# A change to a kernel

A Trainium2 kernel in raw Bass. Each change is traced through the code before it is run; then its result is given, and at the end why.

## The kernel

This version passes the check below. Parts that the changes do not touch are left out, as marked.

~~~python
import concourse.bass as bass
from concourse import mybir
from contextlib import ExitStack
from math import sqrt
def build_program(nc, x, gn_weight, gn_bias, qkv_weight, out_weight, out_bias, Wk, bk, Wq, bq, Wv, bv, Wr, br,
                  router_w, router_b, ln_g, ln_b, W1, b1, W2, b2, out):
    f32, f32r = mybir.dt.float32, mybir.dt.float32r
    i32, u32 = mybir.dt.int32, mybir.dt.uint32
    ALU, ACT, AX = mybir.AluOpType, mybir.ActivationFunctionType, mybir.AxisListType.X
    B, C, H_, W_ = x.shape
    L = H_ * W_
    P = 128
    J = L // P
    HALF = 512
    HEADS0, HD = 4, 32
    PAIRS = HEADS0 // 2
    UNITS = B * PAIRS
    QT, KT = L // P, L // P
# ... lines 19 to 21 left out
    E, D, HID = W1.shape
    HC = HID // P
    TILES = (2 * L + E * (P - 1)) // P
    NT = B * TILES
    NB = 3
    EPS = 1e-5
    STORE_LAG = 9
    GROUPS = J // 2
# ... lines 30 to 36 stand in the diff
    ctx = ExitStack()
    with ctx:
        base = nc.sbuf_base
        room = [0]
        ctx.enter_context(nc.sbuf_tensor("slab", [P, 208 * 1024 - 512], mybir.dt.uint8))
        start = (base + 31) // 32 * 32
        def at(name, shape, dt, offset):
            size = 4
            for n in shape[1:]:
                size *= n
            return nc.alloc_sbuf_tensor_at(name, list(shape), dt, offset=start + offset), offset + size
        def sb(name, shape, dt=f32):
            t, end = at(name, shape, dt, room[0])
            room[0] = (end + 31) // 32 * 32
            return t
# ... lines 52 to 58 stand in the diff
        vcol = sb("vcol", [P, 5 + 2 * E])
        bqv = sb("bqv", [P, 2, P])
        rw = sb("rw", [P, E])
        rb = sb("rb", [P, E])
        ident = sb("ident", [P, P])
# ... lines 64 to 71 left out
        X = sb("X", [P, B, L])
        xn = sb("xn", [P, B, L])
        t2 = sb("t2", [P, B, J, P])
        X2 = sb("X2", [P, B, J, P])
        probs = sb("probs", [P, 3, 2 * HALF])
        vT = sb("vT", [P, B, KT, C])
        attn = sb("attn", [P, B, L])
        wrow = attn[:, 0, :].rearrange("p (j c) -> p j c", j=8)
        gn_row, vrow = attn[0:2, 1, 0:P], attn[0:3 + 2 * E, 1, P:2 * P]
# ... lines 81 to 86 stand in the diff
        QV, o = at("QV", [P, J, 2, P], f32, hl_at)
        QT_sb, o = at("QT_sb", [P, L], f32, o)
        F, o = at("F", [P, J, P], f32, o)
        assert o <= stack_at
# ... lines 91 to 96 left out
        XR, o = at("XR", [P, NB, P], f32, stack_at)
        XTT, o = at("XTT", [P, NB, P], f32, o)
        H1, o = at("H1", [P, NB, HID], f32, o)
        G, o = at("G", [P, NB, HID], f32, o)
        GT, o = at("GT", [P, 2, HC, P], f32, o)
        Y, o = at("Y", [P, NB, D], f32, o)
        YG, o = at("YG", [P, B, 2 * J, D], f32, o)
        OUT, o = at("OUT", [P, B, L], f32, o)
        assert o <= stack_at + 2 * B * HEADS0 * L * 4
        gst = sb("gst", [P, B, 2, 6])
        gmv = sb("gmv", [P, B, 2])
        gtmp = sb("gtmp", [P, B, 4])
        ve = sb("ve", [P, 2 + 3 * B, J])
# ... lines 110 to 117 stand in the diff
        sums = X2[0:64, 1, J // 2:, :].rearrange("p j c -> p (j c)")
        assert TILES * D // 2 <= (J + J // 2) * P
        rec16 = sb("rec16", [64, HALF // 32])
        kneg = sb("kneg", [P, 2])
# ... lines 122 to 136 left out
        assert start + room[0] <= nc.sbuf_usable_end
        ps = ctx.enter_context(nc.psum_tensor("ps", [P, 8 * HALF], f32))
        def bank(i, n=1):
            return ps[:, i * HALF:(i + n) * HALF]
        ld_x = [sem(f"ld_x{b}") for b in range(B)]
        ld_wqkv, ld_w, ld_gn, ld_vec, ld_rows = sem("ld_wqkv"), sem("ld_w"), sem("ld_gn"), sem("ld_vec"), sem("ld_rows")
# ... lines 143 to 148 stand in the diff
        gathered = [[sem(f"gathered{b}_{g}") for g in range(J // 2)] for b in range(B)]
        x_in = [sem(f"x_in{i}") for i in range(NB)]
        y_out = [sem(f"y_out{i}") for i in range(NB)]
        stored = sem("stored")
        dve_chain, pool_chain = sem("dve_chain"), sem("pool_chain")
        ident_ready, consts_ready = sem("ident_ready"), sem("consts_ready")
        wT_ready, wT_sb = sem("wT_ready"), sem("wT_sb")
        vcol_ready, vcol_sb = sem("vcol_ready"), sem("vcol_sb")
        gn_in, gn_out = sem("gn_in"), sem("gn_out")
        var_ready, rstd_ready = sem("var_ready"), sem("rstd_ready")
        xn_ready, resid_ready = sem("xn_ready"), sem("resid_ready")
        qkv_ready, hi_ready, qk_split, v_sb = sem("qkv_ready"), sem("hi_ready"), sem("qk_split"), sem("v_sb")
        slot_ready, slot_used = sem("slot_ready"), sem("slot_used")
        mhl_ready, mrow_ready = sem("mhl_ready"), sem("mrow_ready")
        st_ready, exp_done, pv_done, o_used = sem("st_ready"), sem("exp_done"), sem("pv_done"), sem("o_used")
        proj_ready, t_sb, F_ready = sem("proj_ready"), sem("t_sb"), sem("F_ready")
        keys_ready, kneg_ready, ek_ready = sem("keys_ready"), sem("kneg_ready"), sem("ek_ready")
        qv_ready, qv_sb = sem("qv_ready"), sem("qv_sb")
        ekT_ready, ekT_sb = sem("ekT_ready"), sem("ekT_sb")
        qsub_ready, qexp_ready, qn_ready = sem("qsub_ready"), sem("qexp_ready"), sem("qn_ready")
        ctx_ready, ct_sb, m1_ready, m1_sb = sem("ctx_ready"), sem("ct_sb"), sem("m1_ready"), sem("m1_sb")
        qT_ready, qT_sb, att_ready, n2_ready = sem("qT_ready"), sem("qT_sb"), sem("att_ready"), sem("n2_ready")
        n2T_ready, n2T_sb, lg_ready = sem("n2T_ready"), sem("n2T_sb"), sem("lg_ready")
        lsub_ready, lexp_ready = sem("lsub_ready"), sem("lexp_ready")
        mask_ready, cum_ready, slots_ready, tab_ready = sem("mask_ready"), sem("cum_ready"), sem("slots_ready"), sem("tab_ready")
        x2_ready = sem("x2_ready")
        xT_ready, xT_sb, h_ready, h_sb = sem("xT_ready"), sem("xT_sb"), sem("h_ready"), sem("h_sb")
        g_ready, gT_ready, gT_sb = sem("g_ready"), sem("gT_ready"), sem("gT_sb")
        y_ready, y_sb = sem("y_ready"), sem("y_sb")
        mix_ready, outT_ready, out_sb = sem("mix_ready"), sem("outT_ready"), sem("out_sb")
        def head(u, hd):
            return 2 * (u % PAIRS) + hd
# ... lines 181 to 187 left out
        LAST = NT + 3
        assert LOOP_FROM - 3 >= TILES
        order = [(k, i) for k in range(2 * UNITS) for i in range(RING - 1)]
        for k in range(2 * UNITS):
# ... lines 192 to 198 stand in the diff
        LAYER1_AT = {BEGIN_LAYER1: "residual", 34: "project", 35: "tokens_stats", 37: "tokens", 40: "keys",
                     41: "keys_exp", 42: "query_value0", 43: "query_value1", 45: "keyT", 46: "queries_exp",
                     47: "queries queries_scaled context", 48: "fold", 49: "queryT", 50: "queryT_sb",
                     51: "attend stats", 53: "norm stats2", 55: "tokenT", 56: "tokenT_sb", 57: "logits",
# ... lines 203 to 207 left out
        def run_parts(parts, where, step, b):
            for name in where.get(step, "").split():
                for part in parts.get(name, []):
                    part(b)
# ... lines 212 to 220 left out
        def is_tile(t):
            return 0 <= t < NT
        def stack_loads(u, hd):
            b, n = u // PAIRS, head(u, hd)
# ... lines 225 to 230 stand in the diff
            sp.dma_start(X[:, 0, :], x[0].rearrange("c h w -> c (h w)")).then_inc(ld_x[0], 16)
            for i, v in enumerate((gn_weight, gn_bias)):
                sp.dma_start(gn_row[i:i + 1, :], v.rearrange("(a c) -> a c", a=1)).then_inc(ld_gn, 16)
            sp.dma_start(X[:, 1, :], x[1].rearrange("c h w -> c (h w)")).then_inc(ld_x[1], 16)
            for i, v in enumerate((out_bias, bk, br)):
                sp.dma_start(vrow[i:i + 1, :], v.rearrange("(a c) -> a c", a=1)).then_inc(ld_vec, 16)
            for i, v in enumerate((ln_g, ln_b)):
                sp.dma_start(vrow[3 + i * E:3 + (i + 1) * E, :], v).then_inc(ld_vec, 16)
            sp.dma_start(bqv[:, 0, :], bq.rearrange("(a c) -> a c", a=1).broadcast_to([P, P])).then_inc(ld_rows, 16)
            sp.dma_start(bqv[:, 1, :], bv.rearrange("(a c) -> a c", a=1).broadcast_to([P, P])).then_inc(ld_rows, 16)
            sp.dma_start(rb[:, :], router_b.rearrange("(a c) -> a c", a=1).broadcast_to([P, E])).then_inc(ld_rows, 16)
            sp.dma_start(rw[:, :], router_w).then_inc(ld_rows, 16)
            sp.wait_ge(consts_ready, 1)
            sp.dma_start(Ks[SPLIT:STACK, :, :, :].bitcast(f32).rearrange("s b n (t q) -> s (b n t) q", q=P),
                         ones[:, :]).then_inc(ones_in, 16)
            def stacks(u):
                b = u // PAIRS
                sp.wait_ge(hi_ready, 2 * b + 2)
                sp.wait_ge(qk_split, 2 * b + 2)
                for hd in range(2):
                    for dst, src in stack_loads(u, hd)[0:SP_LOADS if u == 0 and hd else None]:
                        sp.dma_start(dst, src).then_inc(stack_in[u], 16)
            def max_rows(u, qh):
                b, k = u // PAIRS, 2 * u + qh
                sp.wait_ge(mrow_ready, k + 1)
                for hd in range(2):
                    dst = Qs[SPLIT:STACK, b, head(u, hd), qh * HALF:(qh + 1) * HALF]
                    sp.dma_start(dst.bitcast(f32).rearrange("s (t q) -> s t q", t=QH),
                                 mrow[hd * 2 * QH:(hd + 1) * 2 * QH, :].bitcast(f32)).then_inc(mrow_in[k], 16)
            stacks(0)
            stacks(1)
            max_rows(0, 0)
            stacks(2)
            stacks(3)
            for u in range(PAIRS, UNITS):
# ... lines 266 to 280 stand in the diff
                    p = s % NB
                    if s >= NB:
                        sp.wait_ge(xT_ready, t - NB + 1)
                    sp.dma_start(XR[:, p, :], xs[bass.ts(t, P), :]).then_inc(x_in[p], 16)
                if is_tile(s - STORE_LAG):
                    p = (s - STORE_LAG) % NB
                    sp.wait_ge(y_sb, t - STORE_LAG + 1)
                    sp.dma_start(ys[bass.ts(t - STORE_LAG, P), :], Y[:, p, :]).then_inc(y_out[p], 16)
            for b in range(B):
                sp.wait_ge(scattered[b], 16 * 2 * J)
# ... lines 291 to 295 left out
                with sp.Fori(0, turns) as turn:
# ... lines 297 to 302 left out
            for b in range(B):
                sp.wait_ge(out_sb, GROUPS * (b + 1))
                sp.dma_start(out[b].rearrange("c h w -> c (h w)"), OUT[:, b, :]).then_inc(stored, 16)
            sp.wait_ge(stored, 16 * B)
        @block.gpsimd
        def _(pool):
            chain = [0]
            def link(ins):
                chain[0] += 1
                ins.then_inc(pool_chain, 1)
                pool.wait_ge(pool_chain, chain[0])
            def select(t, pattern, base_, mult, op, fill):
                link(nc.gpsimd.affine_select(out=t, in_=t, compare_op=op, fill=fill, base=base_, pattern=pattern,
                                             channel_multiplier=mult))
            link(nc.gpsimd.memset(ident[:, :], 0.0))
            select(ident[:, :], [[-1, P]], 0, 1, ALU.not_equal, 1.0)
# ... lines 319 to 329 left out
                nc.gpsimd.tensor_tensor(rstd[:, i, 0:n], ve[:, i, 0:n], minus_half[:, 0:n], ALU.pow).then_inc(rstd_ready, 1)
            rsqrt(0)
            rsqrt(1)
            pool.wait_ge(hi_ready, 2)
# ... lines 334 to 339 stand in the diff
                nc.gpsimd.tensor_scalar(X[:, b, :], X[:, b, :], vcol[:, 2:3], None, ALU.add).then_inc(resid_ready, 1)
            blocks(bmask, 1.0, HK)
            link(nc.gpsimd.memset(upper[:, :], 1.0))
            select(upper[:, :], [[1, P]], 0, -1, ALU.is_gt, 0.0)
# ... lines 344 to 349 left out
            per = TILES * D // 2
            zeros = X2[:, :, :, :].rearrange("p b j d -> p (b j d)")[:, 0:per]
            link(nc.gpsimd.memset(zeros, 0.0))
            pool.wait_ge(mhl_ready, 1)
# ... lines 354 to 384 left out
        def _(act):
            for n in range(HEADS0):
                src = qkv_weight[n * SPLIT:(n + 1) * SPLIT, :].rearrange("(s i) c -> i s c", s=3)
                act.dma_start(wrow[n * HD:(n + 1) * HD, 0:3, :], src).then_inc(ld_wqkv, 16)
            for n, w in enumerate((out_weight, Wq, Wv, Wk, Wr)):
                act.dma_start(wrow[:, 3 + n, :], w).then_inc(ld_w, 16)
            act.wait_ge(wT_ready, 1)
            nc.scalar.activation(wT[:, 0:3, :], ps[:, 0:3 * P].rearrange("p (j c) -> p j c", j=3),
                                 ACT.Copy).then_inc(wT_sb, 1)
            def split(b):
                act.wait_ge(qkv_ready, 3 * b + 1)
# ... lines 396 to 403 stand in the diff
                if s >= 3:
                    act.wait_ge(pv_done, s - 2)
                nc.scalar.activation(probs[:, s % 3, :], bank(2 + 2 * (s % 2), 2), ACT.Exp).then_inc(exp_done, 1)
            def a_tokens(b):
                act.wait_ge(proj_ready, b + 1)
                nc.scalar.activation(t2[:, b, :, :].rearrange("p j c -> p (j c)"), bank(2 * b, 2),
                                     ACT.Copy).then_inc(t_sb, 1)
            def a_key_exp(b):
                act.wait_ge(kneg_ready, b + 1)
                nc.scalar.activation(EK, bank(0, 2), ACT.Exp, bias=kneg[:, 1:2],
                                     accum_out=ksum[:, 0:1]).then_inc(ek_ready, 1)
            def a_keyT(b):
                act.wait_ge(ekT_ready, b + 1)
                nc.scalar.activation(xn[:, 1, :], bank(0, 2), ACT.Copy).then_inc(ekT_sb, 1)
# ... lines 418 to 421 left out
            def a_queryT(b):
                act.wait_ge(qT_ready, b + 1)
                nc.scalar.activation(QT_sb[:, :], bank(0, 2), ACT.Copy).then_inc(qT_sb, 1)
            def a_tokenT(b):
                act.wait_ge(n2T_ready, b + 1)
                nc.scalar.activation(QT_sb[:, :], bank(0, 2), ACT.Copy).then_inc(n2T_sb, 1)
            def a_route(b):
                act.wait_ge(lsub_ready, b + 1)
                nc.scalar.activation(lg[:, :, :], lg[:, :, :], ACT.Exp).then_inc(lexp_ready, 1)
# ... lines 431 to 443 stand in the diff
                n = s + STRIDE * turn
                if is_tile(s):
                    p = s % NB
                    act.wait_ge(h_sb, n + 1)
# ... lines 448 to 450 left out
                if is_tile(s - 2):
# ... lines 452 to 455 left out
                    nc.scalar.activation(GT[:, p, :, :].rearrange("p c t -> p (c t)"), bank(4 + p),
                                         ACT.Copy).then_inc(gT_sb, 1)
            expert_steps(act, expert_step, layer1)
            for b in range(B):
                v = OUT[:, b, :].rearrange("c (d j) -> c d j", j=J)
                for g in range(GROUPS):
                    k = GROUPS * b + g
                    act.wait_ge(outT_ready, k + 1)
                    nc.scalar.activation(v[:, :, 2 * g:2 * g + 2],
                                         bank(k % 2)[:, 0:2 * P].rearrange("c (j d) -> c d j", j=2),
                                         ACT.Copy).then_inc(out_sb, 1)
        @block.tensor
        def _(pe):
            pe.wait_ge(ident_ready, 1)
            pe.wait_ge(ld_gn, 16 * 2)
            nc.tensor.transpose(ps[:, 2 * HALF:2 * HALF + 2], gn_row, ident[0:2, 0:2]).then_inc(vcol_ready, 1)
            pe.wait_ge(ld_wqkv, 16 * HEADS0)
            for j in range(3):
                last = nc.tensor.transpose(ps[:, j * P:(j + 1) * P], wrow[:, j, :], ident[:, :])
            last.then_inc(wT_ready, 1)
            def weight_transposes():
# ... lines 477 to 479 left out
                for j in range(5):
                    nc.tensor.transpose(ps[:, j * P:(j + 1) * P], wrow[:, 3 + j, :], ident[:, :])
                n = 3 + 2 * E
                nc.tensor.transpose(ps[:, 5 * P:5 * P + n], vrow, ident[0:n, 0:n]).then_inc(wT_ready, 1)
            def group_stats(b, i):
# ... lines 485 to 487 left out
                src = gmv[:, b, 0:1] if i == 0 else gtmp[:, b, 1:2]
                nc.tensor.matmul(bank(GN_BANK[b])[:, i:i + 1], gmat[:, :], src,
                                 start=True, stop=True).then_inc(gn_out, 1)
            def queries_keys(b):
                pe.wait_ge(xn_ready, b + 1)
                if b == 0:
                    pe.wait_ge(wT_sb, 1)
# ... lines 495 to 500 stand in the diff
                    last.then_inc(qkv_ready, 1)
            def values_of(b):
                if b == 0:
# ... lines 504 to 506 left out
                for t in range(KT):
                    last = nc.tensor.matmul(ps[:, 2 * HALF + t * P:2 * HALF + (t + 1) * P],
                                            xn[:, b, t * P:(t + 1) * P], wT[:, 2, :], start=True, stop=True)
                last.then_inc(qkv_ready, 1)
            def max_slot(g):
                k, i = order[g]
                u, qh = k // 2, k % 2
                b = u // PAIRS
                if i == 0 and qh == 0:
                    if u == 0:
                        pe.wait_ge(stack_in[u], 16 * (6 + SP_LOADS))
# ... lines 518 to 538 stand in the diff
                if kt == 0 and hd == 0:
                    pe.wait_ge(mrow_in[2 * u + qh], 16 * 2)
                if s >= 2 and hd == 0:
                    pe.wait_ge(exp_done, s - 1)
                elif hd == 0:
# ... lines 544 to 549 stand in the diff
                if hd:
                    last.then_inc(st_ready, 1)
            def values(u, step, hd):
                s = u * STEPS + step
                b, qh, kt = u // PAIRS, step // KT, step % KT
                o = 2 * u + qh
                if hd == 0:
# ... lines 557 to 559 left out
                n = head(u, hd)
                for i, w in ((hd, vT[:, b, kt, n * HD:(n + 1) * HD]), (2 + hd, ones[:, 0:HD])):
                    last = nc.tensor.matmul(bank(6 + o % 2)[i * HD:(i + 1) * HD, :], w,
                                            probs[:, s % 3, hd * HALF:(hd + 1) * HALF],
                                            start=kt == 0, stop=kt == KT - 1)
                if hd:
                    last.then_inc(pv_done, 1)
            def t_residual(b):
                pe.wait_ge(resid_ready, b + 1)
                if b == 0:
                    pe.wait_ge(slot_used, SLOTS)
                else:
                    pe.wait_ge(exp_done, UNITS * STEPS - 1)
                for j in range(J):
                    nc.tensor.matmul(bank(2 * b, 2)[:, j * P:(j + 1) * P], X[:, b, j::J], ident[:, :],
                                     start=j % 4 == 0, stop=False)
            def t_project(b):
                pe.wait_ge(o_used, 4 * b + 4)
                for j in range(J):
                    last = nc.tensor.matmul(bank(2 * b, 2)[:, j * P:(j + 1) * P], attn[:, b, j::J], wT[:, 3, :],
                                            start=False, stop=j % 4 == 3)
                last.then_inc(proj_ready, 1)
            def t_keys(b):
# ... lines 583 to 585 left out
                for h in range(2):
                    last = nc.tensor.matmul(bank(h), wT[:, 6, :], F[:, 4 * h:4 * h + 4, :].rearrange("d j c -> d (j c)"),
                                            start=True, stop=True)
                last.then_inc(keys_ready, 1)
            def t_query_value(b, h):
# ... lines 591 to 595 left out
                for i in range(J // 2):
                    last = nc.tensor.matmul(bank(QV_BANK[b][h], 2)[:, i * 2 * P:(i + 1) * 2 * P], F[:, 4 * h + i, :],
# ... lines 598 to 610 left out
            def t_fold(b):
                pe.wait_ge(ct_sb, b + 1)
                nc.tensor.matmul(ps[:, HALF:HALF + P], CT, wT[:, 7, :], start=True, stop=True).then_inc(m1_ready, 1)
            def t_queryT(b):
                pe.wait_ge(qn_ready, b + 1)
                pe.wait_ge(m1_sb, b + 1)
                for j in range(J):
                    last = nc.tensor.transpose(ps[:, j * P:(j + 1) * P], QV[:, j, 0, :], ident[:, :])
                last.then_inc(qT_ready, 1)
            def t_attend(b):
                pe.wait_ge(qT_sb, b + 1)
                for h in range(2):
                    last = nc.tensor.matmul(bank(h), M1, QT_sb[:, h * HALF:(h + 1) * HALF], start=True, stop=True)
                last.then_inc(att_ready, 1)
            def t_tokenT(b):
                pe.wait_ge(n2_ready, b + 1)
                for j in range(J):
                    last = nc.tensor.transpose(ps[:, j * P:(j + 1) * P], F[:, j, :], ident[:, :])
                last.then_inc(n2T_ready, 1)
            def t_logits(b):
                pe.wait_ge(n2T_sb, b + 1)
                for j in range(J):
                    last = nc.tensor.matmul(ps[:, j * E:(j + 1) * E], QT_sb[:, j * P:(j + 1) * P], rw[:, :],
                                            start=True, stop=True)
                last.then_inc(lg_ready, 1)
            def t_counts(b):
                pe.wait_ge(mask_ready, b + 1)
                m = mask[:, :, :].rearrange("p e j -> p (e j)")
                nc.tensor.matmul(ps[:, HALF:HALF + E * J], upper[:, :], m, start=True, stop=True)
                nc.tensor.matmul(ps[:, HALF + E * J:HALF + 2 * E * J], ones[:, :], m, start=True,
# ... lines 641 to 653 left out
            values_of(1)
            for g in range(slots_by(0)):
                max_slot(g)
            for hd in range(2):
# ... lines 658 to 677 stand in the diff
                pe.wait_ge(x_in[s % NB], 16 * (s // NB + 1 + STRIDE // NB * turn))
                if s == 0:
                    pe.wait_ge(o_used, 2 * UNITS)
                if s >= 6:
                    pe.wait_ge(y_sb, n - 5)
                nc.tensor.transpose(bank(6 + s % 2)[:, P:2 * P], XR[:, s % NB, :], ident[:, :]).then_inc(xT_ready, 1)
# ... lines 684 to 691 left out
            def expert_step(s, turn):
# ... lines 693 to 696 left out
                if is_tile(s):
                    e = load_expert(s, turn)
                    pe.wait_ge(xT_sb, n + 1)
                    nc.tensor.matmul(bank(2 + s % 2), XTT[:, s % NB, :], w1[:, e, :], start=True,
                                     stop=True).then_inc(h_ready, 1)
                if is_tile(s - 2):
                    pe.wait_ge(g_ready, n - 1)
                    for c in range(HC):
                        last = nc.tensor.transpose(bank(4 + s % 2)[:, c * P:(c + 1) * P],
                                                   G[:, (s - 2) % NB, c * P:(c + 1) * P], ident[:, :])
# ... lines 707 to 711 left out
                if is_tile(s - 3):
# ... lines 713 to 719 left out
                    for c in range(HC):
                        last = nc.tensor.matmul(bank(6 + p)[:, 0:D], GT[:, p, c, :], w2[:, e, c, :], start=c == 0,
# ... lines 722 to 724 left out
            pe.wait_ge(ld_w2, 16 * E)
            expert_steps(pe, expert_step, layer1)
            pe.wait_ge(slots_ready, B)
            for b in range(B):
                for g in range(GROUPS):
# ... lines 730 to 733 left out
                    for j in range(2):
                        last = nc.tensor.transpose(bank(k % 2)[:, j * P:(j + 1) * P], t2[:, b, 2 * g + j, :], ident[:, :])
                    last.then_inc(outT_ready, 1)
        @block.vector
        def _(dve):
            chain = [0]
            def link(ins):
                chain[0] += 1
                ins.then_inc(dve_chain, 1)
                dve.wait_ge(dve_chain, chain[0])
            dve.wait_ge(vcol_ready, 1)
            nc.vector.tensor_copy(vcol[:, 0:2], ps[:, 2 * HALF:2 * HALF + 2]).then_inc(vcol_sb, 1)
            dve.wait_ge(vcol_sb, 1)
            gn_w, gn_b, bk_c, br_c = (vcol[:, i:i + 1] for i in (0, 1, 3, 4))
            def norm_mean(b):
                dve.wait_ge(ld_x[b], 16)
                for h in range(2):
                    last = nc.vector.bn_stats(gst[:, b, h, :], X[:, b, h * HALF:(h + 1) * HALF])
                link(last)
                nc.vector.bn_aggr(gmv[:, b, :], gst[:, b, :, :]).then_inc(gn_in, 1)
            def norm_variance(b):
                dve.wait_ge(gn_out, 2 * b + 1)
                gm, d = gtmp[:, b, 2:3], gtmp[:, b, 0:1]
                link(nc.vector.tensor_copy(gm, bank(GN_BANK[b])[:, 0:1]))
                link(nc.vector.tensor_tensor(d, gmv[:, b, 0:1], gm, ALU.subtract))
                nc.vector.scalar_tensor_tensor(gtmp[:, b, 1:2], d, d, gmv[:, b, 1:2], ALU.mult, ALU.add).then_inc(gn_in, 1)
                dve.wait_ge(gn_out, 2 * b + 2)
                nc.vector.tensor_scalar_add(ve[:, b, 0:1], bank(GN_BANK[b])[:, 1:2], EPS).then_inc(var_ready, 1)
            def norm_scale(b):
                dve.wait_ge(rstd_ready, b + 1)
                gm, sc = gtmp[:, b, 2:3], gtmp[:, b, 0:1]
                link(nc.vector.tensor_tensor(sc, rstd[:, b, 0:1], gn_w, ALU.mult))
                link(nc.vector.scalar_tensor_tensor(gtmp[:, b, 3:4], gm, sc, gn_b, ALU.mult, ALU.subtract))
                nc.vector.tensor_scalar(xn[:, b, :], X[:, b, :], sc, gtmp[:, b, 3:4], ALU.mult,
                                        ALU.subtract).then_inc(xn_ready, 1)
            def split(b, i):
                dve.wait_ge(hi_ready, 2 * b + i + 1)
                if i == 0:
                    nc.vector.scalar_tensor_tensor(q_lo[b][:, :], bank(4, 2), SCORE_SCALE, q_hi[b][:, :].bitcast(f32),
                                                   ALU.mult, ALU.subtract).then_inc(qk_split, 1)
# ... lines 774 to 800 stand in the diff
                dve.wait_ge(pv_done, u * STEPS + (qh + 1) * KT)
                if o:
                    dve.wait_ge(o_used, o)
                link(nc.vector.transpose(sums[:, :], bank(6 + o % 2)[64:128, :]))
                link(nc.vector.reciprocal(rec16[:, :], sums[:, :].rearrange("p (k c) -> p k c", c=32)[:, :, 0]))
                link(nc.vector.transpose(rec[:, :].rearrange("p (k c) -> p k c", c=32),
                                         rec16[:, :].unsqueeze(2).broadcast_to([64, HALF // 32, 32])))
                nc.vector.tensor_tensor(attn[64 * pair:64 * pair + 64, b, qh * HALF:(qh + 1) * HALF],
                                        bank(6 + o % 2)[0:64, :], rec[:, :], ALU.mult).then_inc(o_used, 1)
            def norm_stats(src, i):
                for j in range(J):
                    last = nc.vector.bn_stats(lst[:, j, :], src[:, j, :])
# ... lines 813 to 817 left out
            def norm_apply(src, dst, i, done):
                dve.wait_ge(rstd_ready, i + 1)
                for j in range(J):
                    last = nc.vector.tensor_scalar(dst[:, j, :], src[:, j, :], lmv[:, j, 0:1], rstd[:, i, j:j + 1],
                                                   ALU.subtract, ALU.mult)
# ... lines 823 to 828 left out
            def v_key_max(b):
                dve.wait_ge(keys_ready, b + 1)
                link(nc.vector.tensor_reduce(kneg[:, 0:1], bank(0, 2), AX, ALU.max, negate=True))
                nc.vector.tensor_scalar(kneg[:, 1:2], kneg[:, 0:1], bk_c, bk_c, ALU.subtract, ALU.add).then_inc(kneg_ready, 1)
            def v_query_value(b, h):
                dve.wait_ge(qv_ready, 2 * b + h + 1)
                nc.vector.tensor_tensor(QV[:, 4 * h:4 * h + 4, :, :].rearrange("p j w k -> p j (w k)"),
                                        bank(QV_BANK[b][h], 2).rearrange("p (j k) -> p j k", j=4),
                                        bqv[:, :, :].rearrange("p w k -> p (w k)").unsqueeze(1).broadcast_to([P, 4, 2 * P]),
                                        ALU.add).then_inc(qv_sb, 1)
            def spread_query(i):
                return qst[:, :, :, i].unsqueeze(3).broadcast_to([P, J, HEADS1, HK])
            def v_query_max(b):
                dve.wait_ge(qv_sb, 2 * b + 2)
                q = QV[:, :, 0, :].rearrange("p j (h k) -> p j h k", k=HK)
                link(nc.vector.tensor_reduce(qst[:, :, :, 0], q, AX, ALU.max))
                nc.vector.tensor_tensor(q, q, spread_query(0), ALU.subtract).then_inc(qsub_ready, 1)
# ... lines 846 to 850 left out
            def v_queries_scaled(b):
                q = QV[:, :, 0, :].rearrange("p j (h k) -> p j h k", k=HK)
                nc.vector.tensor_tensor(q, q, spread_query(2), ALU.mult).then_inc(qn_ready, 1)
            def v_context(b):
                dve.wait_ge(ctx_ready, b + 1)
                nc.vector.tensor_tensor(CT, ps[:, 0:P], bmask[:, :], ALU.mult).then_inc(ct_sb, 1)
            def v_fold(b):
# ... lines 858 to 860 left out
                nc.vector.tensor_scalar_mul(M1, ps[:, HALF:HALF + P], ksum[:, 1:2]).then_inc(m1_sb, 1)
# ... lines 862 to 876 left out
            def v_gates(b):
# ... lines 878 to 881 left out
                nc.vector.tensor_tensor(lg[:, :, :], lg[:, :, :], spread_gate(0), ALU.subtract).then_inc(lsub_ready, 1)
            def v_route(b):
# ... lines 884 to 894 left out
                link(nc.vector.tensor_tensor(lst2[:, :, 3], top[:, :, 0], top[:, :, 1], ALU.add))
                link(nc.vector.reciprocal(lst2[:, :, 0], lst2[:, :, 3]))
                nc.vector.tensor_tensor(wts[:, b, :, :], top[:, :, 0:2],
                                        lst2[:, :, 0].unsqueeze(2).broadcast_to([P, J, 2]), ALU.mult)
            def v_choose(b):
                for w in range(2):
                    last = nc.vector.tensor_tensor(hot[:, w, :, :], iota_e[:, :].unsqueeze(2).broadcast_to([P, E, J]),
                                                   topf[:, :, w].unsqueeze(1).broadcast_to([P, E, J]), ALU.is_equal)
                link(last)
                nc.vector.tensor_tensor(mask[:, :, :], hot[:, 0, :, :], hot[:, 1, :, :], ALU.add).then_inc(mask_ready, 1)
            def v_slots(b):
                dve.wait_ge(cum_ready, b + 1)
                link(nc.vector.tensor_copy(tot.rearrange("p e j -> p (e j)"), ps[:, HALF + E * J:HALF + 2 * E * J]))
                link(nc.vector.tensor_tensor_scan(incl.rearrange("p e j -> p (e j)"),
                                                  seg[:, :, :].rearrange("p e j -> p (e j)"),
                                                  tot.rearrange("p e j -> p (e j)"), 0.0, ALU.mult, ALU.add))
                nc.vector.tensor_tensor(slotv, incl, tot, ALU.subtract)
# ... lines 912 to 914 left out
                link(nc.vector.tensor_tensor_scan(cnt[:, 1, :], ones[:, 0:E], cnt[:, 0, :], 0.0, ALU.mult, ALU.add))
                link(nc.vector.tensor_tensor(cnt[:, 2, :], cnt[:, 1, :], cnt[:, 0, :], ALU.subtract))
                link(nc.vector.tensor_tensor(slotv, slotv,
                                             cnt[:, 2, :].unsqueeze(2).broadcast_to([P, E, J]), ALU.add))
                link(nc.vector.tensor_tensor(slotv, slotv,
                                             ps[:, HALF:HALF + E * J].rearrange("p (e j) -> p e j", e=E), ALU.add))
                for w in range(2):
                    link(nc.vector.tensor_tensor(hot[:, w, :, :], hot[:, w, :, :], slotv, ALU.mult))
                    link(nc.vector.tensor_reduce(slotf[:, w, :], hot[:, w, :, :].rearrange("p e j -> p j e"), AX, ALU.add))
                nc.vector.tensor_scalar_add(slots[:, b, :, :], slotf[:, :, :], float(b * TILES * P)).then_inc(slots_ready, 1)
                link(nc.vector.tensor_tensor(cmp, t_iota[:, :, :],
                                             cnt[0:1, 1, :].unsqueeze(1).broadcast_to([1, TILES, E]), ALU.is_ge))
                link(nc.vector.tensor_reduce(tabf[:, :], cmp, AX, ALU.add))
# ... lines 928 to 936 left out
            norm_variance(0)
            norm_scale(0)
            norm_mean(1)
            split(0, 0)
# ... lines 941 to 948 stand in the diff
            for s in range(UNITS * STEPS):
                for g in range(slots_by(s), slots_by(s + 1)):
                    max_slot(g)
# ... lines 952 to 957 left out
            normalise(UNITS - 1, 1)
# ... lines 959 to 967 left out
            def x_copy(s, turn):
# ... lines 969 to 971 left out
                nc.vector.tensor_scalar(XTT[:, s % NB, :], bank(6 + s % 2)[:, P:2 * P], vcol[:, bass.ds(e + 5, 1)],
                                        vcol[:, bass.ds(e + (5 + E), 1)], ALU.mult, ALU.add).then_inc(xT_sb, 1)
            def expert_step(s, turn):
# ... lines 975 to 978 left out
                if is_tile(s):
# ... lines 980 to 985 left out
                    nc.vector.tensor_tensor(H1[:, s % NB, :], bank(2 + s % 2), bias1[:, e, :], ALU.add).then_inc(h_sb, 1)
                if is_tile(s + 2):
                    x_copy(s + 2, turn)
                if is_tile(s - 3):
# ... lines 990 to 994 left out
                    nc.vector.tensor_tensor(Y[:, t % NB, :], bank(6 + t % 2)[:, 0:D], bias2[:, e, :],
                                            ALU.add).then_inc(y_sb, 1)
            dve.wait_ge(ld_b1, 16)
            dve.wait_ge(ld_b2, 16)
# ... lines 999 to 1030 left out
~~~

## The check

Each version is built for the chip and then run in the instruction-level simulator with its race detector on. The run must end, and the outputs must be finite and agree with the reference within bounds. A version can fail by a data race, a semaphore race, a deadlock, NaN or inf, wrong values, a read of memory that it has not written, or a refusal by the build. The simulator fills memory that was never written with NaN and refuses most reads of bytes that still belong to an earlier tile.

## Change 1, to the kernel above

~~~diff
--- before.py
+++ after.py
@@ -30,7 +30,8 @@
     SPLIT = 3 * HD
     STACK = SPLIT + 2
     QH = QT // 2
-    RING = 2 * 2 * QH + 1
+    RING = 2 * QH + 1
+    PLAIN_FIRST = 4
     SLOTS = 2 * UNITS * RING
     xs = nc.dram_tensor("expert_in", (NT * P, D), f32).ap()
     ys = nc.dram_tensor("expert_out", (NT * P, D), f32).ap()
@@ -52,7 +53,9 @@
         def sem(name):
             return ctx.enter_context(nc.semaphore(name))
         w1 = sb("w1", [P, E, HID])
+        bias1_at = room[0]
         bias1 = sb("bias1", [P, E, HID])
+        w2_at = room[0]
         w2 = sb("w2", [P, E, HC, D])
         bias2 = sb("bias2", [P, E, D])
         wT = sb("wT", [P, 8, P])
@@ -81,6 +84,16 @@
         hl_at = room[0]
         q_hi, q_lo, k_hi, k_lo = ([sb(name, [P, L], f32r), at(name + "1", [P, L], f32r, 4 * L * i)[0]]
                                   for i, name in enumerate(("q_hi", "q_lo", "k_hi", "k_lo")))
+        Kd, o = at("Kd", [P, B, HEADS0, HALF], f32r, bias1_at)
+        assert o <= w2_at
+        o = w2_at
+        kd, kd_hi, kd_lo = [None] * B, [None] * B, [None] * B
+        for b_ in range(B):
+            kd[b_], o = at(f"kd{b_}", [P, HALF], f32, o)
+            kd_hi[b_], o = at(f"kd_hi{b_}", [P, HALF], f32r, o)
+            kd_lo[b_], o = at(f"kd_lo{b_}", [P, HALF], f32r, o)
+        above, o = at("above", [P, 2, HALF], f32, o)
+        assert o <= w2_at + 4 * E * HID
         stack_at = room[0]
         Qs = sb("Qs", [P, B, HEADS0, L], f32r)
         Ks = sb("Ks", [P, B, HEADS0, L], f32r)
@@ -110,8 +123,7 @@
         rstd = sb("rstd", [P, 2 + 3 * B, J])
         lst = sb("lst", [P, J, 6])
         lmv = sb("lmv", [P, J, 2])
-        pm = sb("pm", [P, 2, QH, 2])
-        negm = sb("negm", [P, 2, QH])
+        pm = sb("pm", [P, 2, QH])
         mhl = sb("mhl", [P, 2, 2, QH], f32r)
         mrow = sb("mrow", [4 * QH, P], f32r)
         rec = sb("rec", [64, HALF])
@@ -143,6 +155,9 @@
         ld_w1, ld_b1, ld_w2, ld_b2 = sem("ld_w1"), sem("ld_b1"), sem("ld_w2"), sem("ld_b2")
         stack_in = [sem(f"stack_in{u}") for u in range(UNITS)]
         stack_in_pool = sem("stack_in_pool")
+        kd_in = [sem(f"kd_in{u}") for u in range(UNITS)]
+        kb_sb, kd_made, kd_hi_ready, kd_lo_ready = sem("kb_sb"), sem("kd_made"), sem("kd_hi_ready"), sem("kd_lo_ready")
+        diff_ready, above_ready = sem("diff_ready"), sem("above_ready")
         mrow_in = [sem(f"mrow_in{u}_{h}") for u in range(UNITS) for h in range(2)]
         ones_in, xs_zeroed = sem("ones_in"), sem("xs_zeroed")
         scattered = [sem(f"scattered{b}") for b in range(B)]
@@ -192,7 +207,10 @@
             order.insert(min(RING * (k + 1) + 1, len(order)), (k, "rows"))
         assert len(order) == SLOTS
         place = {slot: g for g, slot in enumerate(order)}
-        AHEAD = RING + 12
+        pairs = [g for g, (k, i) in enumerate(order) if i != "rows"]
+        folded = [g for n, g in enumerate(pairs) if n >= PLAIN_FIRST and n % 4 != 3]
+        nth_folded = {g: n for n, g in enumerate(folded)}
+        AHEAD = RING + 6
         def slots_by(s):
             return min(SLOTS, AHEAD + -(-(SLOTS - AHEAD) * s // (2 * STEPS)))
         BEGIN_LAYER1 = 2 * STEPS + 1
@@ -225,6 +243,10 @@
             return [(st[r * HD:(r + 1) * HD, b, n, :].bitcast(f32), part[n * HD:(n + 1) * HD, :].bitcast(f32))
                     for st, parts in ((Qs, (q_hi[b], q_hi[b], q_lo[b])), (Ks, (k_hi[b], k_lo[b], k_hi[b])))
                     for r, part in enumerate(parts)]
+        def kd_loads(u, hd):
+            b, n = u // PAIRS, head(u, hd)
+            return [(Kd[r * HD:(r + 1) * HD, b, n, :].bitcast(f32), part[n * HD:(n + 1) * HD, :].bitcast(f32))
+                    for r, part in enumerate((kd_hi[b], kd_lo[b], kd_hi[b]))]
         block = ctx.enter_context(nc.Block())
         @block.sync
         def _(sp):
@@ -266,15 +288,15 @@
                 sp.wait_ge(stack_in[u], 16 * 12)
             sp.dma_start(w1[:, :, :], W1.rearrange("e d h -> d e h")).then_inc(ld_w1, 16)
             max_rows(0, 1)
+            sp.dma_start(bias2[:, :, :].rearrange("p e h -> p (e h)"),
+                         b2.rearrange("(a e) h -> a (e h)", a=1).broadcast_to([P, E * D])).then_inc(ld_b2, 16)
+            for k in range(2, 2 * UNITS):
+                max_rows(k // 2, k % 2)
+            sp.wait_ge(slot_used, SLOTS)
+            for e in range(E):
+                sp.dma_start(w2[:, e, :, :], W2[e].rearrange("(c p) d -> p c d", p=P)).then_inc(ld_w2, 16)
             sp.dma_start(bias1[:, :, :].rearrange("p e h -> p (e h)"),
                          b1.rearrange("(a e) h -> a (e h)", a=1).broadcast_to([P, E * HID])).then_inc(ld_b1, 16)
-            max_rows(1, 0)
-            for e in range(E):
-                sp.dma_start(w2[:, e, :, :], W2[e].rearrange("(c p) d -> p c d", p=P)).then_inc(ld_w2, 16)
-            sp.dma_start(bias2[:, :, :].rearrange("p e h -> p (e h)"),
-                         b2.rearrange("(a e) h -> a (e h)", a=1).broadcast_to([P, E * D])).then_inc(ld_b2, 16)
-            for k in range(3, 2 * UNITS):
-                max_rows(k // 2, k % 2)
             def move_tiles(s, turn):
                 t = s + NB * turn
                 if is_tile(s):
@@ -334,6 +356,15 @@
             pool.wait_ge(qk_split, 2)
             for dst, src in stack_loads(0, 1)[SP_LOADS:]:
                 pool.dma_start(dst, src).then_inc(stack_in_pool, 16)
+            def kd_stacks(u):
+                b = u // PAIRS
+                pool.wait_ge(kd_hi_ready, b + 1)
+                pool.wait_ge(kd_lo_ready, b + 1)
+                for hd in range(2):
+                    for dst, src in kd_loads(u, hd):
+                        pool.dma_start(dst, src).then_inc(kd_in[u], 16)
+            for u in range(UNITS):
+                kd_stacks(u)
             pool.wait_ge(vcol_sb, 2)
             for b in range(B):
                 pool.wait_ge(xn_ready, b + 1)
@@ -396,8 +427,19 @@
                 nc.scalar.activation(q_hi[b][:, :], bank(4, 2), ACT.Copy, scale=SCORE_SCALE).then_inc(hi_ready, 1)
                 act.wait_ge(qkv_ready, 3 * b + 2)
                 nc.scalar.activation(k_hi[b][:, :], bank(6, 2), ACT.Copy).then_inc(hi_ready, 1)
+                nc.scalar.activation(kd[b][:, :], bank(7), ACT.Copy).then_inc(kb_sb, 1)
                 act.wait_ge(qkv_ready, 3 * b + 3)
                 nc.scalar.activation(vT[:, b, :, :].rearrange("p t c -> p (t c)"), bank(2, 2), ACT.Copy).then_inc(v_sb, 1)
+            def keys_diff(b):
+                act.wait_ge(kd_made, b + 1)
+                nc.scalar.activation(kd_hi[b][:, :], kd[b][:, :], ACT.Copy).then_inc(kd_hi_ready, 1)
+            def max_above(g):
+                if g in nth_folded:
+                    n = nth_folded[g]
+                    act.wait_ge(diff_ready, n + 1)
+                    if n >= 2:
+                        act.wait_ge(slot_used, folded[n - 2] + 1)
+                    nc.scalar.activation(above[:, n % 2, :], bank(1), ACT.Relu).then_inc(above_ready, 1)
             def exps(u, step):
                 s = u * STEPS + step
                 act.wait_ge(st_ready, s + 1)
@@ -431,13 +473,19 @@
             layer1 = {"tokens_stats": [a_tokens], "keys_exp": [a_key_exp], "queries_exp": [a_keyT, a_query_exp],
                       "queryT_sb": [a_queryT], "tokenT_sb": [a_tokenT], "gates_exp": [a_route]}
             split(0)
+            keys_diff(0)
             act.wait_ge(wT_ready, 2)
             nc.scalar.activation(wT[:, 3:8, :], ps[:, 0:5 * P].rearrange("p (j c) -> p j c", j=5),
                                  ACT.Copy).then_inc(wT_sb, 1)
             nc.scalar.activation(vcol[:, 2:], ps[:, 5 * P:5 * P + 3 + 2 * E], ACT.Copy).then_inc(vcol_sb, 1)
             split(1)
+            keys_diff(1)
+            for g in range(slots_by(0)):
+                max_above(g)
             for s in range(UNITS * STEPS):
                 exps(s // STEPS, s % STEPS)
+                for g in range(slots_by(s), slots_by(s + 1)):
+                    max_above(g)
                 run_parts(layer1, LAYER1_AT, s, 0)
             run_parts(layer1, LAYER1_AT_TILE, "before", 1)
             def expert_step(s, turn):
@@ -495,6 +543,8 @@
                 for i, at_ in ((0, 4), (1, 6)):
                     if b:
                         pe.wait_ge(qk_split, i + 1)
+                        if i:
+                            pe.wait_ge(kd_made, b)
                     for h in range(2):
                         last = nc.tensor.matmul(bank(at_ + h), wT[:, i, :], xn[:, b, h * HALF:(h + 1) * HALF],
                                                 start=True, stop=True)
@@ -518,21 +568,33 @@
                         pe.wait_ge(stack_in_pool, 16 * (6 - SP_LOADS))
                     else:
                         pe.wait_ge(stack_in[u], 16 * 12)
-                if g >= 2:
-                    pe.wait_ge(slot_used, g - 1)
-                elif g == 0:
+                if g == 0:
                     pe.wait_ge(wT_sb, 2)
                     pe.wait_ge(vcol_sb, 2)
-                if i != "rows":
-                    hd, t, h = i // (2 * QH), QH * qh + (i // 2) % QH, i % 2
-                    n = head(u, hd)
-                    last = nc.tensor.matmul(bank(g % 2), Qs[0:SPLIT, b, n, t * P:(t + 1) * P],
-                                            Ks[0:SPLIT, b, n, h * HALF:(h + 1) * HALF], start=True, stop=True)
+                if i == "rows":
+                    pe.wait_ge(slot_used, g)
+                    pe.wait_ge(mhl_ready, k + 1)
+                    nc.tensor.transpose(ps[0:4 * QH, 0:P], mhl[:, :, :, :].bitcast(f32).rearrange("p h s t -> p (h s t)"),
+                                        ident[:, :]).then_inc(slot_ready, 1)
+                    return
+                hd, t = i // QH, QH * qh + i % QH
+                n = head(u, hd)
+                q = Qs[0:SPLIT, b, n, t * P:(t + 1) * P]
+                if g:
+                    last_pair = max(x for x in pairs if x < g)
+                    if last_pair in nth_folded:
+                        pe.wait_ge(above_ready, nth_folded[last_pair] + 1)
+                    else:
+                        pe.wait_ge(slot_used, last_pair + 1)
+                if g in nth_folded:
+                    if g == folded[0] or u != order[folded[nth_folded[g] - 1]][0] // 2:
+                        pe.wait_ge(kd_in[u], 16 * 6)
+                    nc.tensor.matmul(bank(1), q, Kd[0:SPLIT, b, n, :], start=True, stop=True).then_inc(diff_ready, 1)
                 else:
-                    pe.wait_ge(mhl_ready, k + 1)
-                    last = nc.tensor.transpose(ps[0:4 * QH, (g % 2) * HALF:(g % 2) * HALF + P],
-                                               mhl[:, :, :, :].bitcast(f32).rearrange("p h s t -> p (h s t)"), ident[:, :])
-                last.then_inc(slot_ready, 1)
+                    nc.tensor.matmul(bank(1), q, Ks[0:SPLIT, b, n, 0:HALF], start=True, stop=True)
+                if g:
+                    pe.wait_ge(slot_used, g)
+                nc.tensor.matmul(bank(0), q, Ks[0:SPLIT, b, n, HALF:L], start=True, stop=True).then_inc(slot_ready, 1)
             def scores(u, step, hd):
                 s = u * STEPS + step
                 b, qh, kt = u // PAIRS, step // KT, step % KT
@@ -544,6 +606,7 @@
                     pe.wait_ge(v_sb, B)
                     pe.wait_ge(qk_split, 2 * B)
                     pe.wait_ge(ones_in, 16)
+                    pe.wait_ge(kd_made, B)
                 n = head(u, hd)
                 last = nc.tensor.matmul(bank(2 + 2 * (s % 2) + hd), Ks[0:STACK, b, n, kt * P:(kt + 1) * P],
                                         Qs[0:STACK, b, n, qh * HALF:(qh + 1) * HALF], start=True, stop=True)
@@ -658,20 +721,19 @@
                 scores(0, 0, hd)
             for s in range(UNITS * STEPS):
                 new = range(slots_by(s), slots_by(s + 1))
-                def max_slots(quarter):
-                    for g in new[len(new) * quarter // 4:len(new) * (quarter + 1) // 4]:
-                        max_slot(g)
                 for hd in range(2):
                     if s + 1 < UNITS * STEPS:
                         scores((s + 1) // STEPS, (s + 1) % STEPS, hd)
-                    max_slots(hd)
+                for g in new[:len(new) // 2]:
+                    max_slot(g)
                 if s == BEGIN_LAYER1:
                     pe.wait_ge(consts_ready, 2)
                     pe.wait_ge(ld_rows, 16 * 4)
                 run_parts(layer1, LAYER1_AT, s, 0)
                 for hd in range(2):
                     values(s // STEPS, s % STEPS, hd)
-                    max_slots(2 + hd)
+                for g in new[len(new) // 2:]:
+                    max_slot(g)
             run_parts(layer1, LAYER1_AT_TILE, "before", 1)
             def x_transpose(s, turn):
                 n = s + STRIDE * turn
@@ -774,27 +836,37 @@
                 else:
                     nc.vector.tensor_tensor(k_lo[b][:, :], bank(6, 2), k_hi[b][:, :].bitcast(f32),
                                             ALU.subtract).then_inc(qk_split, 1)
+                    dve.wait_ge(kb_sb, b + 1)
+                    nc.vector.tensor_tensor(kd[b][:, :], bank(6), kd[b][:, :], ALU.subtract).then_inc(kd_made, 1)
+            def keys_diff(b):
+                dve.wait_ge(kd_hi_ready, b + 1)
+                nc.vector.tensor_tensor(kd_lo[b][:, :], kd[b][:, :], kd_hi[b][:, :].bitcast(f32),
+                                        ALU.subtract).then_inc(kd_lo_ready, 1)
             def max_slot(g):
                 k, i = order[g]
-                if i != "rows":
-                    hd, t, h = i // (2 * QH), (i // 2) % QH, i % 2
-                    dve.wait_ge(slot_ready, g + 1)
-                    nc.vector.tensor_reduce(pm[:, hd, t, h:h + 1], bank(g % 2), AX, ALU.max).then_inc(slot_used, 1)
-                    if i == RING - 2:
-                        dve.wait_ge(slot_used, g + 1)
-                        link(nc.vector.tensor_reduce(negm[:, :, :], pm[:, :, :, :], AX, ALU.max, negate=True))
-                        if k:
-                            dve.wait_ge(slot_ready, place[k - 1, "rows"] + 1)
-                        link(nc.vector.tensor_copy(mhl[:, :, 0, :], negm[:, :, :]))
-                        nc.vector.tensor_tensor(mhl[:, :, 1, :], negm[:, :, :], mhl[:, :, 0, :].bitcast(f32),
-                                                ALU.subtract).then_inc(mhl_ready, 1)
+                dve.wait_ge(slot_ready, g + 1)
+                if i == "rows":
+                    if k:
+                        dve.wait_ge(mrow_in[k - 1], 16 * 2)
+                    nc.vector.tensor_copy(mrow[:, :], ps[0:4 * QH, 0:P]).then_inc(mrow_ready, 1)
+                    dve.wait_ge(mrow_ready, k + 1)
+                    dve.sem_inc(slot_used, 1)
                     return
-                dve.wait_ge(slot_ready, g + 1)
-                if k:
-                    dve.wait_ge(mrow_in[k - 1], 16 * 2)
-                nc.vector.tensor_copy(mrow[:, :], ps[0:4 * QH, (g % 2) * HALF:(g % 2) * HALF + P]).then_inc(mrow_ready, 1)
-                dve.wait_ge(mrow_ready, k + 1)
-                dve.sem_inc(slot_used, 1)
+                most = pm[:, i // QH, i % QH:i % QH + 1]
+                if g in nth_folded:
+                    n = nth_folded[g]
+                    dve.wait_ge(above_ready, n + 1)
+                    nc.vector.tensor_tensor_reduce(above[:, n % 2, :], bank(0), above[:, n % 2, :], scale=1.0, scalar=-3.0e38,
+                                                   op0=ALU.add, op1=ALU.max, accum_out=most).then_inc(slot_used, 1)
+                else:
+                    nc.vector.tensor_reduce(most, bank(0, 2), AX, ALU.max).then_inc(slot_used, 1)
+                if i == RING - 2:
+                    dve.wait_ge(slot_used, g + 1)
+                    if k:
+                        dve.wait_ge(slot_ready, place[k - 1, "rows"] + 1)
+                    link(nc.vector.tensor_scalar_mul(mhl[:, :, 0, :], pm[:, :, :], -1.0))
+                    nc.vector.scalar_tensor_tensor(mhl[:, :, 1, :], pm[:, :, :], -1.0, mhl[:, :, 0, :].bitcast(f32),
+                                                   ALU.mult, ALU.subtract).then_inc(mhl_ready, 1)
             def normalise(u, qh):
                 o = 2 * u + qh
                 b, pair = u // PAIRS, u % PAIRS
@@ -941,8 +1013,10 @@
             norm_variance(1)
             split(0, 1)
             norm_scale(1)
+            keys_diff(0)
             split(1, 0)
             split(1, 1)
+            keys_diff(1)
             dve.wait_ge(vcol_sb, 2)
             for g in range(slots_by(0)):
                 max_slot(g)
~~~

### Trace

1. The diff, hunk by hunk:
   - `RING` becomes 2·4+1 = 9, and `PLAIN_FIRST = 4` is new. `SLOTS` becomes 72.
   - `bias1_at` and `w2_at` are recorded.
   - `Kd` lies over `bias1`. `kd`, `kd_hi`, `kd_lo` and `above` lie over `w2`.
   - `pm` shrinks and `negm` goes. Seven names of semaphores are added.
   - `pairs`, `folded` and `nth_folded` are new. `AHEAD` becomes 15.
   - `kd_loads` is added, and SP loads `w2` and `bias1` after `slot_used >= SLOTS`.
   - Pool gets `kd_stacks`. ACT gets a bank 7 copy, `keys_diff` and `max_above`.
   - PE gets `kd_made` waits and a new `max_slot`, and issues slots in halves.
   - DVE gets the `kd` subtraction, `keys_diff` and a new `max_slot`.

2. Order of slots. There are 64 pairs. Rows k go in at 9(k+1)+1, giving 10, 19, 28, ..., 64, and the last is clamped to 71. The total is 72, so the assert holds. The last pair of k=0 is slot 7, of k=1 slot 16, of k=7 slot 70. `folded` takes pair numbers from 4 with n%4 != 3, which is 45 slots. `slots_by(0)` = 15, `slots_by(7)` = 28, `slots_by(31)` = 71, `slots_by(32)` = 72. Layer 1 begins at 33.

3. Arithmetic. `kd` is bank 6 minus bank 7, so it is first-half keys minus second-half keys. The stack (hi, lo, hi) meets the query stack (hi, hi, lo). Bank 1 holds a−b, Relu makes it max(a−b, 0), and adding bank 0 = b gives max(a, b). `op1=ALU.max` with start −3e38 reduces it into `pm`. The negated maximum is then split as −pm and (−pm) − hi, with the same meaning as before.

4. Space. `Kd` takes 2·4·512·4 = 16384 bytes. The six key tiles take 12288 and `above` 4096, together 16384. The region test is 4·E·HID. H1 fills a 512-column bank, so HID is 512. The shape of E is not printed; the assert `TILES * D // 2 <= (J + J // 2) * P` gives 23·64 = 1472 ≤ 1536 for E = 8, and both new regions then fit exactly. `room` does not grow, and `pm`/`negm` shrink it.

5. Could a weight load overwrite live `Kd` or `above`? SP waits `slot_used` 72. The first folded slot of each unit waits `kd_in[u]` for 16·6, so all Kd writes, and the reads of `kd_hi` and `kd_lo` by those DMAs, precede it. ACT's `above` write precedes the DVE read that counts the slot. The readers of the weights wait `ld_b1` and `ld_w2`. The order holds. The w1 region still holds `q_hi[1]` and its siblings, but none of the new instructions reads them.

6. Bank 1. Slot 5 is folded. PE waits `above_ready` of slot 4 before the diff matmul, and `slot_used >= 5` before bank 0. Slot 7 is plain: it waits for the Relu of slot 6, then `slot_used >= 7`. Slot 8, folded, waits `slot_used >= 8`, after DVE read both banks. Slot 11 follows rows 10: its last pair is 9, and bank 0 waits `slot_used >= 11`. Last, slot 70 is pair 63, plain, and rows 71 waits 71. MATMULs complete in order, as the Trainium skill's page "TensorE: Matmul & The Clock Gate" says, so one increment on the second matmul covers both.

7. The `above` buffers. For n=2, ACT waits `slot_used` of folded[0]+1. DVE reads and overwrites `above[n % 2]` in one instruction with one PSUM input and one SBUF input. That satisfies the one-PSUM-input rule. No slot is reused early.

8. Could the start deadlock? ACT runs split(0), then `keys_diff(0)` needs `kd_made` 1. DVE gives it in split(0,1), needing `kb_sb` 1 from inside ACT's split(0). DVE's `keys_diff(0)` follows norm_scale(1) and needs only `kd_hi_ready` 1. PE's second key product waits `kd_made` 1. Pool's `kd_stacks` for units 2 and 3 waits `kd_hi_ready` and `kd_lo_ready` of 2, after both rsqrt calls. PE's order in the lines left out cannot be checked; from the printed lines no cycle appears.

9. The main loop. Before step 0, ACT issues 15 `max_above` calls and PE 15 slots; neither needs exps. In step s, exps(s) needs scores(s), issued one iteration earlier, so ACT reaches `max_above` before PE needs `above_ready`. PE's later half follows values(s), which needs exps(s). SP's max_rows(1) follows the stack waits, which need nothing from it. scores for half 1 are issued at iteration 7, when slots_by(7)=28 has passed rows 19. Half 2 comes at 15, with 42 > 28. No cycle.

10. Bank 7 at the split. ACT runs `k_hi` with `hi_ready`, then `kd[b]` from `bank(7)`. DVE's `k_lo` reads `bank(6, 2)` after `hi_ready` only. Are two engines reading bank 7 unordered? Yes: `kb_sb` is waited only after `k_lo` is issued. No bytes of it are written then, so there is no data hazard. The skill's page "PSUM — Partial Sum Buffer" does say that reads against reads raise a collision on the chip. This stays open, depending on whether the check counts two reads. The following write to banks 6 and 7 is ordered by `kd_made`.

11. `pm` reuse. The final `scalar_tensor_tensor` of slot 7 reads `pm`, with only `mhl_ready` incremented. Slot 8 writes `pm[:, 0, 0:1]` on the same engine. DVE waits `slot_ready` 9 and `above_ready`, neither implying the earlier instruction is complete. It is a write after a read on one strictly FIFO engine, where the earlier reader streams first. The passing code waits `o_used` before rewriting `rec`, so a strict detector could object. The read after write on `pm` itself is closed by `dve.wait_ge(slot_used, g + 1)`.

12. Rows. mrow is copied from `ps[0:16, 0:128]`, after PE waited `slot_used >= g` and `mhl_ready`. The previous mrow DMA is waited. The `mhl` rewrite waits for the rows slot of k−1.

13. Weighing. Values, space, counts and the new bank handoffs close. The riskiest new access is ACT's read of bank 7 beside DVE's `k_lo` read, which is read-only on both sides; the later overwrite is closed by `pe.wait_ge(kd_made, b)`. The `pm` reuse is closed by the engine's own order. If either is counted, the failure would be a data race. The more likely forecast, by a small margin, is that the version passes.

Verdict before the run: it passes the check (chance of passing: 60 in 100).

### Result

The version failed with a data race.

~~~text
PsumBankConflict: PSUM bank conflict (core 0): DVE READ(ps) and the earlier Activation READ(ps) both use PSUM bank 7, partitions 0-31, and nothing orders them: the earlier instruction is Activation instruction #13 and engine DVE is only synchronized with Activation instructions through #12.
Prior Instruction I-760 : ACT Activation out=[dt.float32@kd0_83_set:[[512, 128], [1, 512]]] in=[dt.float32@ps_set+3584:[[4096, 128], [1, 512]], 0, 1, 0] func=ActivationFunctionType.Copy  update:S[kb_sb]++1
Current Instruction I-4412 : DVE TensorTensor wait:S[hi_ready]>=2 out=[dt.float32r@k_lo_80_set:[[1024, 128], [1, 1024]]] in=[dt.float32@ps_set+3072:[[4096, 128], [1, 1024]], dt.float32@k_hi_78_set:[[1024, 128], [1, 1024]]] op=AluOpType.subtract  update:S[qk_split]++1
~~~

## Trying a fix

Step 10 found this: Activation instruction #13, the `kd[b]` copy that raises `kb_sb`, reads bank 7, while the DVE `k_lo` read waits only for `hi_ready` 2, hence #12. The existing `kb_sb` wait has to precede `k_lo`; it then also covers the `kd` subtraction.

~~~diff
--- before.py
+++ after.py
@@ -835,7 +835,7 @@
                                                    ALU.mult, ALU.subtract).then_inc(qk_split, 1)
                 else:
+                    dve.wait_ge(kb_sb, b + 1)
                     nc.vector.tensor_tensor(k_lo[b][:, :], bank(6, 2), k_hi[b][:, :].bitcast(f32),
                                             ALU.subtract).then_inc(qk_split, 1)
-                    dve.wait_ge(kb_sb, b + 1)
                     nc.vector.tensor_tensor(kd[b][:, :], bank(6), kd[b][:, :], ALU.subtract).then_inc(kd_made, 1)
             def keys_diff(b):
~~~

ACT issues the copy straight after `k_hi` and needs nothing from DVE for it, so the earlier wait adds no cycle. It orders the two bank 7 reads for both values of `b`, and `kd_made` still guards the next write. Counts and space stay as they were. The remaining risk is a fault hidden so far, such as the reuse of `pm` after the unwaited `scalar_tensor_tensor`, or the new `tensor_tensor_reduce`. Passing is the likelier outcome. Chance of passing: 77 in 100.

The patched version failed with a data race.

~~~text
RaceCondition: Single-core race (core 0)
WRITE(pm_110) without proper synchronization with prior op READ(pm_110) which is DVE instruction #42, but this WRITE is only synchronized with DVE instructions through #41.
Prior Instruction I-4454 : DVE TensorScalarPtr wait:S[dve_chain]>=11 out=[dt.float32r@mhl_111_set+4:[[16, 128], [8, 2], [1, 4]]] in=[dt.float32@pm_110_set:[[8, 128], [1, 8]], -1, dt.float32@mhl_111_set:[[16, 128], [8, 2], [1, 4]]] op0=AluOpType.mult reverse0=False op1=AluOpType.subtract reverse1=False apply_transpose=False is_tensor_scalar_addr=False is_scalar_tensor_tensor=True is_tensor_tensor_scan=False negate_second_output=False  update:S[mhl_ready]++1
[cut]
~~~

### A second try, on top of the first

The bank 7 fault is gone: DVE now runs past the key split, and a race that step 11 had left open shows. The prior operation, I-4454, is DVE instruction #42, the `scalar_tensor_tensor` that reads `pm` and writes the low half of `mhl`. It raises only `mhl_ready`, and DVE never waits for that. The write named is cut off in the message; from the code it is the next pair's `accum_out=most` or `tensor_reduce(most, ...)`. Its waits, `slot_ready` and `above_ready`, leave DVE synchronized through #41, the linked `tensor_scalar_mul`. Change 1 set this off by reading `pm` directly where the passing code read the separate `negm`. A wait for `mhl_ready` at `k + 1` directly after the read covers both forms of the later write, for every `k`.

~~~diff
--- before.py
+++ after.py
@@ -868,4 +868,5 @@
                     nc.vector.scalar_tensor_tensor(mhl[:, :, 1, :], pm[:, :, :], -1.0, mhl[:, :, 0, :].bitcast(f32),
                                                    ALU.mult, ALU.subtract).then_inc(mhl_ready, 1)
+                    dve.wait_ge(mhl_ready, k + 1)
             def normalise(u, qh):
                 o = 2 * u + qh
~~~

`mhl_ready` is raised once per `k`, only by this DVE instruction, so the wait is met by work already issued and can close no cycle. The next write of `pm` then follows the completed read. No count or address changes. What remains is a fault that the race hid, perhaps in the handoffs of `above`, in the overlays on `bias1` and `w2`, or in the values. Those handoffs close when recounted, so passing is likelier. Chance of passing: 78 in 100.

The patched version passed the check.

The last run passes: both reported races are closed, so the patch cures them under the check; it was not run on a chip. The second wait had no run without the first, and whether ordinary queue order would protect `pm` on hardware is not shown. The first wait gives up any overlap of `k_lo` with ACT's `kd` copy. Keeping a separate `negm`, with its reduction from `pm` linked, would be another place to mend the second race (not run). The change's folding stays whole.

## Why change 1 failed

The rule comes from the message, and the skill page on PSUM agrees: two engines must not touch one PSUM bank and partition quadrant unordered, even if both only read. Before the change no ACT read of bank 7 followed `k_hi` within the same `split(b)`, so `hi_ready` covered ACT's last read there for that `b`.

The second run adds a rule of the check: a write on DVE needs a wait or an explicit drain that covers that engine's earlier read of those bytes; program order alone does not count. In the passing code `link` completed the reduction that read `pm` into `negm` before `pm` was written again.

On a chip the first fault can do harm: the page measured `PSUM_COLLISION` and wrong data for overlapping ScalarE and VectorE reads. Whether the streams meet in bank 7 in a given run depends on timing (not run).

The trace in hindsight. Step 10 found the exact pair and then let it go: "This stays open, depending on whether the check counts two reads." The page it cited says that reads against reads raise the error. "No bytes of it are written then, so there is no data hazard" was also wrong for PSUM: the page reports colliding readers getting wrong data. Step 13 then set the pair aside as read-only and forecast a pass; the `pe.wait_ge(kd_made, b)` that it cites orders only PE's later write.

Step 11 found the second race too, and noted that "a strict detector could object". Step 13 called it "closed by the engine's own order"; the run after the first patch shows that the check does not accept that order. The patched version waits there and passes.

Step 4 inferred E = 8 from an assert that only bounds it; the size does not follow strictly. The slot counts of steps 2, 6 and 9 recount correctly.

To carry over. When a change adds an engine's access to a PSUM bank, list every other engine's access to the same bank and 32-partition quadrants, reads included, and find the wait that orders each pair. A semaphore raised by the preceding instruction does not cover the new one. When a change gives a tile a new last reader, as dropping an intermediate tile does, find the wait or explicit drain that completes that reader before the tile is written again; this check asks for it between two DVE instructions too.
